# A change to a kernel

A Trainium2 kernel in raw Bass. Each change is traced through the code before it is run; then its result is given, and at the end why.

## The inputs

The reference program's inputs, by name, type and shape:

~~~text
x: float32 [64, 256, 256]
adj: int32 [256, 256]
L0_gnn_mlp1_w: float32 [256, 512]
L0_gnn_mlp1_b: float32 [512]
L0_gnn_mlp2_w: float32 [512, 256]
L0_gnn_mlp2_b: float32 [256]
L0_gnn_W_fc: float32 [512, 512]
L0_gnn_a_fc: float32 [1024, 1]
L0_gnn_W_hand: float32 [256, 256]
L0_gnn_a_hand: float32 [512, 1]
L0_ffn_attention_mask: float32 [8, 1, 1, 4096]
L0_ffn_wr: float32 [256, 1]
L0_ffn_br: float32 [1]
L0_ffn_w1: float32 [256, 1024]
L0_ffn_b1: float32 [1024]
L0_ffn_w2: float32 [1024, 256]
L0_ffn_b2: float32 [256]
L1_gnn_W: float32 [256, 256]
L1_gnn_a: float32 [512, 1]
L1_ffn_W_in: float32 [256, 1160]
L1_ffn_conv_w: float32 [640, 4]
L1_ffn_conv_b: float32 [640]
L1_ffn_dt_bias: float32 [8]
L1_ffn_A_log: float32 [8]
L1_ffn_D: float32 [8]
L1_ffn_norm_w: float32 [512]
L1_ffn_W_out: float32 [512, 256]
L1_ffn_W_lin: float32 [256, 256]
L1_ffn_b_lin: float32 [256]
~~~

## The kernel

This version passes the check below. Parts that the changes do not touch are left out, as marked.

~~~python
from contextlib import ExitStack
import numpy as np
import concourse.bass as bass
from concourse import mybir
ALU = mybir.AluOpType
ACT = mybir.ActivationFunctionType
F32 = mybir.dt.float32
I32 = mybir.dt.int32
AX_X = mybir.AxisListType.X
P = 128
EPS = 1e-5
ALPHA = 0.2
# ... lines 13 to 15 left out
STEPS = {
    "tensor": [
        ("b_res", 1), ("b_bcast", 1), ("q_ffn2", 2), ("b_pturn", 1), ("q_scatter", 2), ("b_att", 1),
        ("m_xbc_a", 3), ("a_turn", 0), ("m_xbc_b", 3), ("m_da", 3), ("g_turn", 2), ("a_mlp1.0", 0),
        ("g_proj", 2), ("a_mlp1.1", 0), ("g_bcast", 2), ("m_cum_col", 3), ("a_fc.0", 0), ("a_fc.1", 0),
        ("a_bcast", 0), ("m_cb", 3), ("g_pturn", 2), ("q_route", 1), ("m_xrow", 3), ("g_att", 2),
        ("a_att.0", 0), ("a_att.1", 0), ("q_gather", 1), ("q_ffn1.0", 1), ("m_y.0", 3), ("m_y.1", 3),
        ("a_uturn", 0), ("q_ffn1.1", 1), ("m_yturn", 3), ("a_mlp2", 0), ("m_out", 3), ("m_turn", 2),
        ("b_proj", 0), ("m_z", 2),
    ],
    "scalar": [
        ("b_proj", 1), ("m_z", 3), ("m_dt_exp", 3), ("b_exp", 1), ("b_pturn", 1), ("b_att", 1), ("b_elu_b", 1),
        ("a_turn", 0), ("m_xbc_a", 3), ("m_xbc_b", 3), ("g_turn", 2), ("g_proj", 2), ("a_mlp1", 0),
        ("m_silu", 3), ("g_exp", 2), ("g_pturn", 2), ("a_factors", 0), ("q_route", 1), ("a_fcol", 0),
        ("m_xrow", 3), ("m_decay.0", 3), ("g_att", 2), ("a_att", 0), ("q_gather", 1), ("m_decay.1", 3),
        ("a_elu_b", 0), ("m_yturn", 3), ("q_gelu_a", 1), ("m_gated", 3), ("a_mlp2", 0), ("m_turn", 2),
        ("q_gelu_c", 1),
    ],
    "vector": [
        ("q_ffn2", 2), ("b_proj", 1), ("a_stats", 0), ("b_mask", 1), ("b_lrelu", 1), ("b_max", 1),
        ("q_scatter", 2), ("m_gate", 3), ("b_pturn", 1), ("q_x2", 2), ("g_stats", 2), ("a_norm", 0),
# ... lines 37 to 50 stand in the diff
        ("a_load", 0), ("m_spread", 3), ("a_residual", 0), ("m_store", 3),
    ],
}
def log1p_coefficients(degree):
    nodes = (1 + np.cos(np.pi * (np.arange(64) + 0.5) / 64)) / 18
    root = np.sqrt(nodes)
    return [float(c) for c in np.polynomial.polynomial.polyfit(nodes, np.arctanh(root) / root, degree)]
def gnn_ffn_mamba_kernel(nc, x, adj, mlp1_w, mlp1_b, mlp2_w, mlp2_b, W_fc, a_fc, W_hand, a_hand,
                         wr, br, w1, b1, w2, b2, gW, ga, W_in, conv_w, conv_b, dt_bias, A_log, D_skip,
                         norm_w, W_out, W_lin, b_lin, out):
    B, N, D = x.shape
    H = mlp1_w.shape[1]
    F = w1.shape[1]
    DI = W_out.shape[0]
    NH = D_skip.shape[0]
    HD = DI // NH
    DS = (conv_w.shape[0] - DI) // 2
    TAPS = conv_w.shape[1]
    U = N // P
    KD = D // P
    KH = H // P
    KF = F // P
    KI = DI // P
    KX = KI + 1
    TOPK = max(1, int(0.5 * N)) - 1
    PAD = TAPS - 1
# ... lines 77 to 80 left out
    with ExitStack() as ctx:
        def sb(name, shape, dt=F32):
            return ctx.enter_context(nc.sbuf_tensor(name, shape, dt))
# ... lines 84 to 100 left out
        w_in = sb("w_in", [P, KD, W_in.shape[1]])
        w_conv = sb("w_conv", [P, KX, TAPS])
        c_conv = sb("c_conv", [P, KX])
# ... lines 104 to 172 left out
        rank = sb("rank", [P, U])
        pick = sb("pick", [P, U, P])
        pickT = sb("pickT", [P, N])
        selT = sb("selT", [P, KD, P])
        ga_ = sb("ga_", [P, KF, P])
        gsq = sb("gsq", [P, KF, P])
# ... lines 179 to 185 stand in the diff
        bT = sb("bT", [DS, N])
        cT = sb("cT", [DS, N])
        dt_raw = sb("dt_raw", [P, U * NH])
        dt_a = sb("dt_a", [P, U * NH])
        dt_e = sb("dt_e", [P, U * NH])
        dt_p = sb("dt_p", [P, U * NH])
# ... lines 192 to 196 left out
        cumcol = sb("cumcol", [P, U, NH])
        cumB = sb("cumB", [P, NH, N])
        dec0 = sb("dec0", [P, NH, N])
        dec1 = sb("dec1", [P, NH, P])
# ... lines 201 to 215 left out
        M0, M1, M2 = bank("M0"), bank("M1"), bank("M2")
        def two(b):
            return b[:, :].rearrange("p (u n) -> p u n", u=2)
        def rows1(half, u, extra=0):
            return (A0, A1)[u][:, 0:D + extra] if half == 0 else A2[:, u * D:(u + 1) * D]
        NAMES = """a_stats a_rstd a_xn a_xT_ps a_xT  q_stats q_rstd q_xn
            g_stats g_rstd g_xn g_xT_ps g_xT  m_stats m_rstd m_xn m_xT_ps m_xT
            o1_ps o1_ready h1_ps h1_a h1_b f1_ready fb_ps top_ready gcol_ready
            arg_ready args_ready fac_ready bd_ready low_ready p1_ready y1_ps r1_ready e1_ready e1m_ready
            e1x_ready u1_ready u1T_ps z1_ready o2_ps o2_ready x1_ready
            b_h_ps b_hp b_fc b_fb_ps b_sc b_lr b_nmax b_pr b_pT_ps b_pT b_rr b_y_ps b_ea b_eb b_ec b_ue
            res_ps v1_ready
            g_h_ps g_hp g_fc g_fb_ps g_sc g_lr g_nmax g_pr g_pT_ps g_pT g_rr g_y_ps g_ea g_eb g_ue
# ... lines 229 to 237 stand in the diff
        x0_loaded = sem("x0_loaded")
        cum_stored = sem("cum_stored")
        cum_spread = sem("cum_spread")
        out_stored = sem("out_stored")
# ... lines 242 to 248 stand in the diff
        a_gat_b = yg
        w_out_s = dec0[:, 0:KI, 0:D]
        w_outT = dec0[:, KI:KI + KD + 2, 0:D]
        w_lin_s = ygT[:, 0:KD, 0:D]
        a_log_s = dt_a[:, 0:NH]
        with nc.Block() as setup:
# ... lines 255 to 259 left out
            loads.append((adj_i.bitcast(I32), adj.rearrange("(u p) n -> p u n", p=P)))
# ... lines 261 to 274 left out
            loads.append((w_conv[:], conv_w.rearrange("(k p) t -> p k t", p=P)))
# ... lines 276 to 285 left out
            loads.append((c_conv[:], col(conv_b, KX)))
# ... lines 287 to 295 left out
            def _(sp):
                with nc.allow_non_contiguous_dma("parameters, once"):
                    for dst, src in loads:
                        sp.dma_start(dst, src).then_inc(LD, 16)
# ... lines 300 to 326 left out
            def _(v):
# ... lines 328 to 335 left out
                done(nc.vector.tensor_scalar(adj_f, adj_i.bitcast(I32), 0, None, ALU.is_gt))
                settle()
                done(nc.vector.tensor_scalar(mask0[:], adj_f, -1.0, NEG, ALU.add, ALU.mult))
                settle()
                done(nc.vector.tensor_reduce(rs["g"][:], adj_f, AX_X, ALU.add))
# ... lines 341 to 345 left out
                for u in range(U):
                    done(nc.vector.tensor_scalar(mask1[:, u, :], mask0[:, u, :], nmax["g"][:, u:u + 1], None, ALU.add))
# ... lines 348 to 365 left out
                for m in range(KD):
                    v.wait_ge(PEs, m + 1)
                    done(nc.vector.tensor_copy(w_outT[:, 2 * m:2 * m + 2, :].rearrange("p a n -> p (a n)"),
                                               (A0, A1)[m][:, :]))
                v.wait_ge(PEs, KD + 1)
                for t in range(KI):
# ... lines 372 to 378 stand in the diff
                act.wait_ge(LD, 16 * len(loads))
                nc.scalar.activation(dt_e[:, 0:NH], a_log_s, ACT.Exp).then_inc(AC, 1)
            @setup.tensor
            def _(pe):
                pe.wait_ge(LD, 16 * len(loads))
                pe.wait_ge(PL, 3)
# ... lines 385 to 391 left out
                for t in range(KI):
                    for m in range(KD):
                        last = nc.tensor.matmul((M0, M1)[t // 2][:, (t % 2) * D:(t % 2 + 1) * D],
# ... lines 395 to 397 left out
        def turns(eng, name, steps):
# ... lines 399 to 401 left out
            def turn(t):
                for step, lag in order:
                    b = t - lag
                    if not (isinstance(b, int) and not 1 <= b <= B):
# ... lines 406 to 412 left out
        def parts(name, step, count):
            return {f"{name}.{i}": lambda b, i=i: step(b, i) for i in range(count)}
        def nth(b, per, i):
            return b * per - (per - i)
        def before(eng, semaphore, b):
            if not (isinstance(b, int) and b < 2):
                eng.wait_ge(semaphore, b - 1)
        block = ctx.enter_context(nc.Block())
        @block.sync
        def _(sp):
            def a_load(b):
                before(sp, S["a_xn"], b)
                sp.dma_start(x_in[:], x[b - 1].rearrange("(u p) d -> p u d", p=P)).then_inc(x_loaded, 16)
            def a_residual(b):
                before(sp, S["x1_ready"], b)
                sp.dma_start(x0[:], x[b - 1].rearrange("(u p) d -> p u d", p=P)).then_inc(x0_loaded, 16)
            def m_spread(b):
# ... lines 430 to 432 left out
                sp.dma_start(cumB[:], cum_dram.partition_broadcast(P)).then_inc(cum_spread, 16)
# ... lines 434 to 440 left out
        def _(pool):
# ... lines 442 to 444 left out
            def gate(semaphore, b, part=0):
                after(semaphore, b)
                c = GATES.setdefault((semaphore.name, part), len(GATES))
                nc.gpsimd.tensor_tensor(gate_cols[:, c:c + 1], ones[:, 0:1], ones[:, 0:1], ALU.add)
            def rstd_of(k):
                def step(b):
                    after(S[f"{k}_stats"], nth(b, 2, 2))
                    nc.gpsimd.tensor_tensor(var[k][:], mv[k][:, :, 1], epsilon[:], ALU.add).then_inc(S[f"{k}_rstd"], 1)
                    after(S[f"{k}_rstd"], nth(b, 2, 1))
                    nc.gpsimd.tensor_tensor(rstd[k][:], var[k][:], power[:], ALU.pow).then_inc(S[f"{k}_rstd"], 1)
                return step
            def a_elu_a(b):
                gate(S["e1_ready"], b)
                nc.gpsimd.tensor_scalar(e1m[:], e1[:], 1.0, None, ALU.min).then_inc(S["e1m_ready"], 1)
            def clip(k):
                def step(b):
                    gate(S[f"{k}_ea"], b)
                    nc.gpsimd.tensor_scalar(eb[k][:], ea[k][:], 1.0, None, ALU.min).then_inc(S[f"{k}_eb"], 1)
                return step
            def q_turn(b):
                if not (isinstance(b, int) and b < 2):
                    gate(S["x2_ready"], b - 1)
                after(S["q_xn"], b)
                nc.gpsimd.tensor_tensor(xs[:], x1[:], xn["q"][:], ALU.add).then_inc(S["xs_ready"], 1)
            def q_gelu_b(b):
                gate(S["gsq_ready"], b)
                nc.gpsimd.tensor_scalar(gpl[:], gsq[:], GELU_CUBE, 1.0, ALU.mult, ALU.add).then_inc(S["gpl_ready"], 1)
            def m_turn(b):
                if not (isinstance(b, int) and b < 2):
                    gate(out_stored, 16 * (b - 1))
                after(S["m_xn"], b)
                nc.gpsimd.tensor_tensor(x3b[:], x3[:], c_lin[:, None, :].to_broadcast([P, U, D]),
                                        ALU.add).then_inc(S["x3b_ready"], 1)
            def m_dt(b):
                after(S["dt_copied"], b)
                nc.gpsimd.tensor_tensor(dt_a[:], dt_raw[:], c_dt[:, :, :].rearrange("p u h -> p (u h)"),
                                        ALU.add).then_inc(S["dt_a_ready"], 1)
            CHAIN = 13
            def m_dt_log(b):
                gate(S["dt_e_ready"], b)
                w = dt_w
                links = [
                    lambda: nc.gpsimd.tensor_tensor(w[0][:], dt_e[:], twos[:], ALU.add),
# ... lines 488 to 491 left out
                    lambda: nc.gpsimd.tensor_tensor(w[5][:], w[4][:], log_c[:, 3, :], ALU.add),
                    lambda: nc.gpsimd.tensor_tensor(w[6][:], w[5][:], w[3][:], ALU.mult),
                    lambda: nc.gpsimd.tensor_tensor(w[7][:], w[6][:], log_c[:, 2, :], ALU.add),
                    lambda: nc.gpsimd.tensor_tensor(w[8][:], w[7][:], w[3][:], ALU.mult),
                    lambda: nc.gpsimd.tensor_tensor(w[9][:], w[8][:], log_c[:, 1, :], ALU.add),
                    lambda: nc.gpsimd.tensor_tensor(w[10][:], w[9][:], w[3][:], ALU.mult),
                    lambda: nc.gpsimd.tensor_tensor(w[11][:], w[10][:], log_c[:, 0, :], ALU.add),
# ... lines 499 to 501 left out
                for i, link in enumerate(links):
                    if i:
                        pool.wait_ge(S["dt_chain"], nth(b, CHAIN, i))
                    link().then_inc(S["dt_chain"], 1)
                after(S["dt_chain"], b * CHAIN)
                nc.gpsimd.tensor_tensor(dt[:, :, :].rearrange("p u h -> p (u h)"), w[12][:], dt_p[:],
                                        ALU.add).then_inc(S["dt_ready"], 1)
            def m_da(b):
# ... lines 510 to 523 stand in the diff
                nc.gpsimd.tensor_tensor(xdt[:, :, :].rearrange("p u (h d) -> p (u h) d", h=NH), heads,
                                        dt8[:, :, :].rearrange("p u h -> p (u h)")[:, :, None]
                                        .to_broadcast([P, U * NH, HD]), ALU.mult).then_inc(S["xdt_ready"], 1)
                after(S["xdt_ready"], b)
                for u in range(U):
                    last = nc.gpsimd.tensor_tensor(xr[:, u, :].rearrange("p (h d) -> p h d", h=NH),
                                                   xr[:, u, :].rearrange("p (h d) -> p h d", h=NH),
                                                   d_row[:, :, None].to_broadcast([P, NH, HD]), ALU.mult)
                last.then_inc(S["dx_ready"], 1)
            def m_rms(b):
                gate(S["ss_ready"], b)
                nc.gpsimd.tensor_scalar(ms[:], ss[:], 1.0 / DI, 4.0 * EPS, ALU.mult, ALU.add)\
                    .then_inc(S["rms_ready"], 1)
                after(S["rms_ready"], nth(b, 2, 1))
                nc.gpsimd.tensor_tensor(rms[:], ms[:], power[:], ALU.pow).then_inc(S["rms_ready"], 1)
# ... lines 539 to 545 stand in the diff
            def evac_T(k, src):
                def step(b):
                    act.wait_ge(S[f"{k}_xT_ps"], b)
                    nc.scalar.copy(xT[k][:], two(src)).then_inc(S[f"{k}_xT"], 1)
                return step
            def a_mlp1(b):
                for ps, i, m0 in ((A1, 1, 0), (A2, 2, 2)):
                    act.wait_ge(S["o1_ps"], nth(b, 2, i))
                    for m in (m0, m0 + 1):
                        last = nc.scalar.activation(o1T[:, m, :], ps[:, (m - m0) * N:(m - m0 + 1) * N], ACT.Relu,
                                                    bias=c_mlp1[:, m:m + 1])
                last.then_inc(S["o1_ready"], 1)
            def a_fcol(b):
                act.wait_ge(S["f1_ready"], b)
                for u in range(U):
                    last = nc.scalar.activation(h1[:, u, 0, 0:D], (A0, A1)[u][:, 0:D], ACT.Identity, bias=1.0)
                last.then_inc(S["h1_a"], 1)
            def a_factors(b):
                act.wait_ge(S["gcol_ready"], b)
                nc.scalar.activation(bcol[:], gcol[:], ACT.Exp)
                nc.scalar.activation(dcol[:], gcol[:], ACT.Exp, scale=ALPHA).then_inc(S["bd_ready"], 1)
                act.wait_ge(S["args_ready"], b)
                nc.scalar.activation(fac[:], args[:], ACT.Exp).then_inc(S["fac_ready"], 1)
                act.wait_ge(S["fac_ready"], b)
                act.wait_ge(S["bd_ready"], b)
                for u in range(U):
                    last = nc.scalar.activation(low[:, u, :], fac[:, 1, :], ACT.Copy, scale=dcol[:, u:u + 1])
                last.then_inc(S["low_ready"], 1)
            def a_att(b):
                act.wait_ge(S["r1_ready"], b)
                for half in range(H // D):
                    act.wait_ge(S["y1_ps"], nth(b, 2, half + 1))
                    for u in range(U):
                        last = nc.scalar.activation(e1[:, u, half * D:(half + 1) * D], rows1(half, u), ACT.Exp,
                                                    bias=-1.0, scale=r1[:, u:u + 1])
                last.then_inc(S["e1_ready"], 1)
            def a_elu_b(b):
                act.wait_ge(S["e1m_ready"], b)
                nc.scalar.activation(e1x[:], e1m[:], ACT.Exp, bias=-1.0).then_inc(S["e1x_ready"], 1)
            def a_mlp2(b):
                act.wait_ge(S["o2_ps"], b)
                for m in range(KD):
                    last = nc.scalar.activation(o2T[:, m, :], A1[:, m * N:(m + 1) * N], ACT.Relu,
                                                bias=c_mlp2[:, m:m + 1])
                last.then_inc(S["o2_ready"], 1)
            def proj(k, banks):
                def step(b):
                    act.wait_ge(S[f"{k}_fc"], b)
                    for u in range(U):
                        last = nc.scalar.activation(hp[k][:, u, :], banks[u][:, 0:D], ACT.Identity, bias=1.0)
                    last.then_inc(S[f"{k}_hp"], 1)
                return step
            def softmax(k):
                def step(b):
                    act.wait_ge(S[f"{k}_nmax"], b)
                    for u in range(U):
                        last = nc.scalar.activation(pr[k][:, u, :], lr[k][:, u, :], ACT.Exp,
                                                    bias=nmax[k][:, u:u + 1], accum_out=rs[k][:, u:u + 1])
                    last.then_inc(S[f"{k}_pr"], 1)
                return step
            def pturn(k, ps):
                def step(b):
                    act.wait_ge(S[f"{k}_pT_ps"], b)
                    nc.scalar.copy(pT[k][:], two(ps)).then_inc(S[f"{k}_pT"], 1)
                return step
            def elu_exp(k, ps):
                def step(b):
                    act.wait_ge(S[f"{k}_y_ps"], b)
                    act.wait_ge(S[f"{k}_rr"], b)
                    for u in range(U):
                        last = nc.scalar.activation(ea[k][:, u, :], two(ps)[:, u, :], ACT.Exp, bias=-1.0,
                                                    scale=rr[k][:, u:u + 1])
                    last.then_inc(S[f"{k}_ea"], 1)
                return step
            def b_elu_b(b):
                act.wait_ge(S["b_eb"], b)
                nc.scalar.activation(ec[:], eb["b"][:], ACT.Exp, bias=-1.0).then_inc(S["b_ec"], 1)
            def q_route(b):
                act.wait_ge(S["w_ps"], b)
                nc.scalar.activation(wrow[:], Q0[:, 0:N], ACT.Identity, bias=c_route[:, 0:1])\
                    .then_inc(S["wrow_ready"], 1)
            def q_gather(b):
                act.wait_ge(S["sel_ps"], b)
                nc.scalar.copy(pickT[:], Q0[:, 0:N])
                nc.scalar.copy(selT[:], Q0[:, N:].rearrange("p (k r) -> p k r", k=KD)).then_inc(S["sel_ready"], 1)
            def q_gelu_a(b):
                act.wait_ge(S["ga_ready"], b)
                nc.scalar.activation(gsq[:], ga_[:], ACT.Square).then_inc(S["gsq_ready"], 1)
# ... lines 634 to 647 stand in the diff
                act.wait_ge(S["dt_abs"], b)
                nc.scalar.activation(dt_p[:], dt_a[:], ACT.Relu)
                nc.scalar.activation(dt_e[:], dt_w[13][:], ACT.Exp, scale=-1.0).then_inc(S["dt_e_ready"], 1)
            def m_silu(b):
                act.wait_ge(S["conv"], nth(b, 3, 3))
                before(act, S["ss_ready"], b)
                nc.scalar.activation(th[:], acc[:], ACT.Tanh, scale=0.5).then_inc(S["th_ready"], 1)
            def m_z(b):
                for u in range(U):
                    act.wait_ge(S["z_ps"], nth(b, 3, u + 1))
                    last = nc.scalar.copy(dt_raw[:, u * NH:(u + 1) * NH], (M1, M0)[u][:, D:D + NH])
                    if u == U - 1:
                        last.then_inc(S["dt_copied"], 1)
                    nc.scalar.activation(tz[:, u, 0:D], (M1, M0)[u][:, 0:D], ACT.Tanh, scale=0.5)\
                        .then_inc(S["tz_ready"], 1)
                act.wait_ge(S["z_ps"], nth(b, 3, 3))
                nc.scalar.activation(tz[:, :, D:], two(M2), ACT.Tanh, scale=0.5).then_inc(S["tz_ready"], 1)
            def m_xrow(b):
                for u in range(U):
                    act.wait_ge(S["xr_ps"], nth(b, 2, u + 1))
# ... lines 668 to 676 stand in the diff
                    last = nc.scalar.activation(ysq[:, u, :], yg[:, u, :], ACT.Square, accum_out=ss[:, u:u + 1])
                last.then_inc(S["ss_ready"], 1)
            def m_yturn(b):
                for i, ps in ((1, M0), (2, M1)):
                    act.wait_ge(S["yT_ps"], nth(b, 2, i))
                    last = nc.scalar.copy(ygT[:, 2 * i - 2:2 * i, :], two(ps))
                last.then_inc(S["yT_ready"], 1)
            turns(nc.scalar, "scalar", dict(
                a_turn=evac_T("a", A0), g_turn=evac_T("g", Q0), m_turn=evac_T("m", M0),
                a_mlp1=a_mlp1, a_fcol=a_fcol, a_factors=a_factors, a_att=a_att, a_elu_b=a_elu_b, a_mlp2=a_mlp2,
                b_proj=proj("b", (A0, A2)), g_proj=proj("g", (Q0, Q1)),
                b_exp=softmax("b"), g_exp=softmax("g"), b_pturn=pturn("b", A2), g_pturn=pturn("g", Q1),
# ... lines 689 to 691 left out
                **parts("m_decay", m_decay, 2), m_xrow=m_xrow, m_gated=m_gated, m_yturn=m_yturn))
        @block.vector
        def _(v):
            def stats(k, src, ready):
                def step(b):
                    v.wait_ge(*((x_loaded, 16 * b) if ready is None else (S[ready], b)))
                    for u in range(U):
                        last = nc.vector.bn_stats(bn[k][:, u, :], src[:, u, :])
                    last.then_inc(S[f"{k}_stats"], 1)
                    v.wait_ge(S[f"{k}_stats"], nth(b, 2, 1))
# ... lines 702 to 706 left out
            def norm(k, src):
                def step(b):
                    v.wait_ge(S[f"{k}_rstd"], nth(b, 2, 2))
                    for u in range(U):
                        last = nc.vector.tensor_scalar(xn[k][:, u, :], src[:, u, :], mv[k][:, u, 0:1],
                                                       rstd[k][:, u:u + 1], ALU.subtract, ALU.mult)
                    last.then_inc(S[f"{k}_xn"], 1)
                return step
            def a_fc(b):
                v.wait_ge(S["h1_ps"], nth(b, 2, 1))
                nc.vector.tensor_scalar(h1[:, :, 1, 0:D], two(A2), 1.0, None, ALU.add).then_inc(S["h1_b"], 1)
            def a_fcol(b):
                v.wait_ge(S["h1_ps"], nth(b, 2, 2))
# ... lines 720 to 722 left out
            def a_maxima(b):
# ... lines 724 to 726 left out
                nc.vector.tensor_scalar(arg[:], A2[:, 0:N], top[:, 0:1], 1.0 - ALPHA, ALU.add, ALU.mult)\
                    .then_inc(S["arg_ready"], 1)
                nc.vector.tensor_scalar(gcol[:], f1[:, :, 1], top[:, 0:1], None, ALU.subtract)\
# ... lines 730 to 734 left out
            def a_probs(b):
# ... lines 736 to 740 left out
            def a_att(b):
                v.wait_ge(S["y1_ps"], nth(b, 2, 1))
# ... lines 743 to 745 left out
            def a_elu_c(b):
# ... lines 747 to 754 left out
            def a_uturn(b):
                for i, ps, c in ((1, A2, 0), (2, A0, 2)):
                    v.wait_ge(S["u1T_ps"], nth(b, 2, i))
                    last = nc.vector.scalar_tensor_tensor(out=z1T[:, c:c + 2, :].rearrange("p c n -> p (c n)"), in0=ps[:, :],
                                                   scalar=-1.0, in1=o1T[:, c:c + 2, :].rearrange("p c n -> p (c n)"),
                                                          op0=ALU.add, op1=ALU.add)
# ... lines 761 to 768 left out
            def mask(k, ps, m):
                def step(b):
                    v.wait_ge(S[f"{k}_fb_ps"], b)
                    for u in range(U):
                        last = nc.vector.scalar_tensor_tensor(out=sc[k][:, u, :], in0=m[:, u, :],
                                                              scalar=fc[k][:, u, 0:1], in1=ps[:, N:2 * N],
                                                              op0=ALU.add, op1=ALU.add)
# ... lines 776 to 794 left out
            def elu_max(k, ps, e, ready):
                def step(b):
                    v.wait_ge(S[ready], b)
                    for u in range(U):
                        last = nc.vector.scalar_tensor_tensor(out=ue[k][:, u, :], in0=two(ps)[:, u, :],
# ... lines 800 to 803 left out
            def b_x1(b):
                v.wait_ge(S["b_ue"], b)
                v.wait_ge(S["res_ps"], b)
                nc.vector.scalar_tensor_tensor(out=v1[:, :, :].rearrange("p u d -> p (u d)"), in0=A1[:, :], scalar=-1.0,
                                               in1=ue["b"][:, :, :].rearrange("p u d -> p (u d)"), op0=ALU.add,
                                               op1=ALU.add).then_inc(S["v1_ready"], 1)
                v.wait_ge(S["v1_ready"], b)
                v.wait_ge(x0_loaded, 16 * b)
                before(v, S["xs_ready"], b)
                nc.vector.scalar_tensor_tensor(out=x1[:], in0=v1[:], scalar=0.0, in1=x0[:], op0=ALU.max, op1=ALU.add)\
                    .then_inc(S["x1_ready"], 1)
            def g_x3(b):
                v.wait_ge(S["g_ue"], b)
                before(v, S["x3b_ready"], b)
                nc.vector.scalar_tensor_tensor(out=x3[:], in0=ue["g"][:], scalar=-1.0, in1=x2[:], op0=ALU.add,
                                               op1=ALU.add).then_inc(S["x3_ready"], 1)
# ... lines 820 to 826 left out
            def q_route_col(b):
# ... lines 828 to 833 left out
            def q_rank(b):
                v.wait_ge(S["wcol_ready"], b)
                spare = gsq[:, :, :].rearrange("p (a c) r -> p a (c r)", a=4)
                for u in range(U):
                    nc.vector.tensor_scalar(spare[:, 2 * u, :], wrow[:], wcol[:, u:u + 1], None,
                                            ALU.is_gt, ALU.add, accum_out=above[:, u:u + 1])
# ... lines 840 to 845 left out
                nc.vector.tensor_tensor(rank[:], above[:], ties[:], ALU.add).then_inc(S["rank_ready"], 1)
# ... lines 847 to 850 left out
            def q_gelu_a(b):
                for i, ps, k in ((1, Q0, 0), (2, Q1, KF // 2)):
                    v.wait_ge(S["up_ps"], nth(b, 2, i))
                    last = nc.vector.tensor_tensor(ga_[:, k:k + KF // 2, :], ps[:, :].rearrange("p (k r) -> p k r", r=P),
                                                   c_up[:, k:k + KF // 2, None].to_broadcast([P, KF // 2, P]), ALU.add)
# ... lines 856 to 859 left out
            def q_ffn2(b):
                v.wait_ge(S["gt_ready"], b)
                nc.vector.scalar_tensor_tensor(out=gl[:], in0=gt[:], scalar=1.0, in1=ga_[:], op0=ALU.add, op1=ALU.mult)\
                    .then_inc(S["gl_ready"], 1)
            def q_scatter(b):
                v.wait_ge(S["yff_ps"], b)
                nc.vector.tensor_tensor(yff[:], Q0[:, 0:D], c_down[:], ALU.add).then_inc(S["yff_ready"], 1)
            def q_x2(b):
                v.wait_ge(S["sc_ps"], b)
                v.wait_ge(S["xs_ready"], b)
                for u in range(U):
                    last = nc.vector.scalar_tensor_tensor(out=x2[:, u, :], in0=two(Q1)[:, u, :], scalar=wcol[:, u:u + 1],
# ... lines 872 to 886 stand in the diff
                c = acc
                nc.vector.scalar_tensor_tensor(out=xc[:, 0:KI, :], in0=th[:, 0:KI, :], scalar=1.0, in1=c[:, 0:KI, :],
                                               op0=ALU.add, op1=ALU.mult)
                nc.vector.scalar_tensor_tensor(out=bT[:], in0=th[0:DS, KI, :], scalar=1.0, in1=c[0:DS, KI, :],
                                               op0=ALU.add, op1=ALU.mult)
                nc.vector.scalar_tensor_tensor(out=cT[:], in0=th[DS:, KI, :], scalar=1.0, in1=c[DS:, KI, :],
# ... lines 893 to 904 stand in the diff
            def m_gate(b):
                for i, (cols, z) in enumerate(((tz[:, 0, 0:D], M1[:, 0:D]), (tz[:, 1, 0:D], M0[:, 0:D]),
                                               (tz[:, :, D:], two(M2)))):
                    v.wait_ge(S["tz_ready"], nth(b, 3, i + 1))
# ... lines 909 to 927 stand in the diff
                nc.vector.tensor_tensor(xr[:, u, :], (M1, M2)[u][:, :], xr[:, u, :], ALU.add)\
                    .then_inc(S["ysum"], 1)
                v.wait_ge(S["ysum"], nth(b, 2, u + 1))
                nc.vector.tensor_tensor(yg[:, u, :], xr[:, u, :], gz[:, u, :], ALU.mult)\
                    .then_inc(S["yg_ready"], 1)
            def m_out(b):
                v.wait_ge(S["out_ps"], b)
                v.wait_ge(S["rms_ready"], nth(b, 2, 2))
                v.wait_ge(S["x3b_ready"], b)
                for u in range(U):
                    last = nc.vector.scalar_tensor_tensor(out=x4[:, u, :], in0=two(M2)[:, u, :], scalar=rms[:, u:u + 1],
                                                          in1=x3b[:, u, :], op0=ALU.mult, op1=ALU.add)
                last.then_inc(S["x4_ready"], 1)
            turns(nc.vector, "vector", dict(
                a_stats=stats("a", x_in, None), q_stats=stats("q", x1, "x1_ready"),
                g_stats=stats("g", x2, "x2_ready"), m_stats=stats("m", x3, "x3_ready"),
                a_norm=norm("a", x_in), q_norm=norm("q", x1), g_norm=norm("g", x2), m_norm=norm("m", x3),
                a_fc=a_fc, a_fcol=a_fcol, a_maxima=a_maxima, a_probs=a_probs, a_att=a_att, a_elu_c=a_elu_c,
                a_uturn=a_uturn, b_proj=fcol("b", (A0, A2)), g_proj=fcol("g", (Q0, Q1)), b_mask=mask("b", A0, mask0),
                g_mask=mask("g", Q0, mask1), b_lrelu=lrelu("b"), g_lrelu=lrelu("g"),
                b_max=rowmax("b"), g_max=rowmax("g"), b_pturn=rowsum("b"),
                g_pturn=rowsum("g"), b_elu_c=elu_max("b", A2, ec, "b_ec"), g_elu_b=elu_max("g", Q1, eb["g"], "g_eb"),
                b_x1=b_x1, g_x3=g_x3, q_route=q_route, q_route_col=q_route_col, q_rank=q_rank,
# ... lines 951 to 957 stand in the diff
            def spread_column(row, column):
                return nc.tensor.transpose(row, column.to_broadcast([P, P]), ident[:])
            def turn_rows(k, ps, freed=None):
                def step(b):
                    pe.wait_ge(S[f"{k}_xn"], b)
                    if freed is not None:
                        before(pe, S[freed], b)
                    for c in range(KD):
                        for u in range(U):
                            last = nc.tensor.transpose(ps[:, c * N + u * P:c * N + (u + 1) * P],
# ... lines 968 to 970 left out
            def a_mlp1(b, i):
                pe.wait_ge(S["a_xT"], b)
                before(pe, S[("v1_ready", "b_ue")[i]], b)
                ps, m0 = ((A1, 0), (A2, 2))[i]
                for m in (m0, m0 + 1):
                    for k in range(KD):
                        last = nc.tensor.matmul(ps[:, (m - m0) * N:(m - m0 + 1) * N],
# ... lines 978 to 996 left out
            def a_att(b, half):
# ... lines 998 to 1005 left out
            def a_uturn(b):
                pe.wait_ge(S["u1_ready"], b)
                for ps, c0 in ((A2, 0), (A0, 2)):
                    for c in (c0, c0 + 1):
                        for u in range(U):
                            last = nc.tensor.transpose(ps[:, (c - c0) * N + u * P:(c - c0) * N + (u + 1) * P],
# ... lines 1012 to 1020 left out
            def proj(k, ready, src, w, banks):
                def step(b):
                    pe.wait_ge(S[ready], b)
                    for u in range(U):
                        for c in range(KD):
                            last = nc.tensor.matmul(banks[u][:, 0:D + 2], src[:, c, u * P:(u + 1) * P], w[:, c, :],
# ... lines 1027 to 1029 left out
            def bcast(k, ps):
                def step(b):
                    pe.wait_ge(S[f"{k}_hp"], b)
                    for u in range(U):
                        last = spread_column(ps[:, N + u * P:N + (u + 1) * P], fc[k][:, u, 1:2])
# ... lines 1035 to 1043 left out
            def pturn(k, ps):
                def step(b):
                    pe.wait_ge(S[f"{k}_pr"], b)
                    for j in range(U):
                        for u in range(U):
                            last = nc.tensor.transpose(ps[:, j * N + u * P:j * N + (u + 1) * P],
# ... lines 1050 to 1052 left out
            def att(k, ps):
                def step(b):
                    pe.wait_ge(S[f"{k}_pT"], b)
                    pe.wait_ge(S[f"{k}_hp"], b)
                    for u in range(U):
                        for j in range(U):
                            last = nc.tensor.matmul(ps[:, u * D:(u + 1) * D], pT[k][:, j, u * P:(u + 1) * P],
# ... lines 1060 to 1062 left out
            def q_route(b):
                pe.wait_ge(S["wsum_ready"], b)
                before(pe, S["g_sc"], b)
# ... lines 1066 to 1077 left out
            def q_ffn1(b, i):
                pe.wait_ge(S["sel_ready"], b)
                if i:
                    before(pe, S["g_ue"], b)
                ps, m0 = ((Q0, 0), (Q1, KF // 2))[i]
                for m in range(m0, m0 + KF // 2):
                    for c in range(KD):
                        last = nc.tensor.matmul(ps[:, (m - m0) * P:(m - m0 + 1) * P], w_up[:, c, m * P:(m + 1) * P],
# ... lines 1086 to 1098 left out
            def xbc_tile(ps, at, k):
                for c in range(KD):
                    last = nc.tensor.matmul(ps[:, at:at + N], w_in[:, c, X0 + k * P:X0 + (k + 1) * P], xT["m"][:, c, :],
                                            start=(c == 0), stop=(c == KD - 1))
                return last
            def m_xbc_a(b):
                pe.wait_ge(S["gz_ready"], nth(b, 3, 1))
                xbc_tile(M1, N, 4).then_inc(S["xbc_ps"], 1)
                pe.wait_ge(S["gz_ready"], nth(b, 3, 3))
                xbc_tile(M2, 0, 0)
                xbc_tile(M2, N, 1).then_inc(S["xbc_ps"], 1)
            def m_xbc_b(b):
                xbc_tile(M0, 0, 2)
                xbc_tile(M0, N, 3).then_inc(S["xbc_ps"], 1)
            def m_z(b):
                pe.wait_ge(S["m_xT"], b)
                for u in range(U):
                    for c in range(KD):
                        last = nc.tensor.matmul((M1, M0)[u][:, 0:D + NH], xT["m"][:, c, u * P:(u + 1) * P],
                                                w_in[:, c, Z0:Z0 + D + NH], start=(c == 0), stop=(c == KD - 1))
                    last.then_inc(S["z_ps"], 1)
                before(pe, S["x4_ready"], b)
                for u in range(U):
                    for c in range(KD):
                        last = nc.tensor.matmul(M2[:, u * D:(u + 1) * D], xT["m"][:, c, u * P:(u + 1) * P],
                                                w_in[:, c, Z1:Z1 + DI - D], start=(c == 0), stop=(c == KD - 1))
# ... lines 1125 to 1131 stand in the diff
            def m_cum_col(b):
                pe.wait_ge(S["cumT_ready"], b)
                for u in range(U):
                    last = nc.tensor.transpose(M1[:, u * P:(u + 1) * P], cumT[:, u * P:(u + 1) * P], ident[:])
                last.then_inc(S["cumc_ps"], 1)
            def m_cb(b):
                pe.wait_ge(S["xc_ready"], b)
                pe.wait_ge(S["cumcol_ready"], b)
                nc.tensor.matmul(M1[:, 0:N], bT[:, 0:P], cT[:, :], start=True, stop=True)
                nc.tensor.matmul(M1[:, N:N + P], bT[:, P:], cT[:, P:], start=True, stop=True).then_inc(S["cb_ps"], 1)
# ... lines 1142 to 1148 stand in the diff
                    last.then_inc(S["xr_ps"], 1)
            def m_y(b, u):
                pe.wait_ge(S["mix_ready"], nth(b, 2, u + 1))
                pe.wait_ge(S["xdt_ready"], b)
                for h in range(NH):
                    for s in range(u + 1):
                        lhsT = dec0[:, h, u * P:(u + 1) * P] if s == 0 else dec1[:, h, :]
                        last = nc.tensor.matmul((M1, M2)[u][:, h * HD:(h + 1) * HD], lhsT,
                                                xdt[:, s, h * HD:(h + 1) * HD], start=(s == 0), stop=(s == u))
                last.then_inc(S["y_ps"], 1)
            def m_yturn(b):
                pe.wait_ge(S["yg_ready"], nth(b, 2, 2))
                for ps, c0 in ((M0, 0), (M1, 2)):
                    for c in (c0, c0 + 1):
                        for u in range(U):
                            last = nc.tensor.transpose(ps[:, (c - c0) * N + u * P:(c - c0) * N + (u + 1) * P],
                                                       yg[:, u, c * P:(c + 1) * P], ident[:])
                    last.then_inc(S["yT_ps"], 1)
            def m_out(b):
                pe.wait_ge(S["yT_ready"], b)
                for u in range(U):
                    for c in range(KI):
                        last = nc.tensor.matmul(M2[:, u * D:(u + 1) * D], ygT[:, c, u * P:(u + 1) * P], w_comb[:, c, :],
                                                start=(c == 0), stop=(c == KI - 1))
                last.then_inc(S["out_ps"], 1)
            turns(nc.tensor, "tensor", dict(
                a_turn=turn_rows("a", A0, "b_sc"), g_turn=turn_rows("g", Q0),
                m_turn=turn_rows("m", M0, "yT_ready"), **parts("a_mlp1", a_mlp1, 2), **parts("a_fc", a_fc, 2),
                a_bcast=a_bcast, **parts("a_att", a_att, H // D), a_uturn=a_uturn,
                a_mlp2=a_mlp2, b_proj=proj("b", "o2_ready", o2T, w_hand, (A0, A2)),
                g_proj=proj("g", "g_xT", xT["g"], w_gat, (Q0, Q1)), b_res=b_res, b_bcast=bcast("b", A0),
                g_bcast=bcast("g", Q0), b_pturn=pturn("b", A2), g_pturn=pturn("g", Q1), b_att=att("b", A2),
                g_att=att("g", Q1), q_route=q_route, q_gather=q_gather, **parts("q_ffn1", q_ffn1, 2),
                q_ffn2=q_ffn2, q_scatter=q_scatter, m_xbc_a=m_xbc_a, m_xbc_b=m_xbc_b, m_z=m_z, m_da=m_da,
                m_cum_col=m_cum_col, m_cb=m_cb, m_xrow=m_xrow, **parts("m_y", m_y, U), m_yturn=m_yturn, m_out=m_out))
# ... lines 1184 to 1187 left out
def kernel(**inputs):
# ... lines 1189 to 1194 left out
    for name in _INS:
        a = _np.ascontiguousarray(inputs[name])
        arrays[f"in_{name}"] = a
        args.append(nc.dram_tensor(f"in_{name}", a.shape, _mybir.dt.from_np(a.dtype), kind="ExternalInput").ap())
    args.append(nc.dram_tensor("out_0", inputs["x"].shape, F32, kind="ExternalOutput").ap())
# ... lines 1200 to 1202 left out
~~~

## The check

Each version is built for the chip and then run in the instruction-level simulator with its race detector on. The run must end, and the outputs must be finite and agree with the reference within bounds. A version can fail by a data race, a semaphore race, a deadlock, NaN or inf, wrong values, a read of memory that it has not written, or a refusal by the build. The simulator fills memory that was never written with NaN and refuses most reads of bytes that still belong to an earlier tile.

## Change 1, to the kernel above

~~~diff
--- before.py
+++ after.py
@@ -37,14 +37,14 @@
         ("b_elu_c", 1), ("g_norm", 2), ("b_x1", 1), ("m_scan", 3), ("q_stats", 1), ("m_conv_b.0", 3),
         ("g_proj", 2), ("m_conv_b.1", 3), ("g_mask", 2), ("m_conv_b.2", 3), ("g_lrelu", 2), ("q_norm", 1),
         ("a_fc", 0), ("m_cum_col", 3), ("g_max", 2), ("m_silu", 3), ("a_fcol", 0), ("q_route", 1),
-        ("g_pturn", 2), ("a_maxima", 0), ("m_decay.0", 3), ("a_probs", 0), ("q_route_col", 1), ("m_cb", 3),
-        ("q_rank", 1), ("a_att", 0), ("m_decay.1", 3), ("m_mix.0", 3), ("m_mix.1", 3), ("a_elu_c", 0),
+        ("g_pturn", 2), ("a_maxima", 0), ("a_probs", 0), ("q_route_col", 1), ("m_cb", 3),
+        ("q_rank", 1), ("a_att", 0), ("m_mix.0", 3), ("m_mix.1", 3), ("a_elu_c", 0),
         ("g_elu_b", 2), ("m_y.0", 3), ("m_y.1", 3), ("a_uturn", 0), ("g_x3", 2), ("m_stats", 2),
         ("q_gelu_a", 1), ("m_norm", 2), ("q_gelu_b", 1), ("m_out", 3),
     ],
     "gpsimd": [
         ("m_dt", 3), ("a_norm", 0), ("m_dt_log", 3), ("b_elu_a", 1), ("g_norm", 2), ("m_da", 3),
-        ("m_conv_a", 3), ("q_norm", 1), ("q_turn", 1), ("m_xrow", 3), ("a_elu_a", 0), ("g_elu_a", 2),
+        ("q_norm", 1), ("q_turn", 1), ("m_xrow", 3), ("a_elu_a", 0), ("g_elu_a", 2),
         ("m_turn", 3), ("m_norm", 2), ("q_gelu_b", 1), ("m_rms", 3),
     ],
     "sync": [
@@ -179,7 +179,7 @@
         gpl = gq = gt = gl = gsq
         yff = sb("yff", [P, D])
         xs = sb("xs", [P, U, D])
-        xbc = sb("xbc", [P, KX, PAD + N])
+        bc_in = sb("bc_in", [P, PAD + N])
         acc = sb("acc", [P, KX, N])
         th = sb("th", [P, KX, N])
         xc = acc
@@ -229,9 +229,9 @@
             wsum_ready w_ps wrow_ready wcol_ready counts_ready rank_ready pick_ready sel_ps sel_ready
             up_ps ga_ready gsq_ready gpl_ready gq_ready gt_ready gl_ready yff_ps yff_ready sc_ps xs_ready
             x2_ready x3_ready
-            xbc_ps xbc_ready acc_ready conv th_ready xc_ready
+            xbc_ps acc_ready conv th_ready xc_ready
             dt_copied dt_a_ready dt_abs dt_e_ready dt_chain dt_ready dA_ps cumT_ready cumc_ps cumcol_ready
-            cb_ps cb_ready z_ps tz_ready gz_ready xr_ps xr_ready xdt_ready dx_ready decarg_ready dec_ready mix_ready
+            cb_ps cb_ready z_ps tz_ready gz_ready xr_ps xr_ready xdt_ready dx_ready dec0_ready dec1_ready mix_ready
             y_ps ysum yg_ready ss_ready da_ready rms_ready yT_ps yT_ready out_ps x3b_ready x4_ready"""
         S = {name: sem(name) for name in NAMES.split()}
         x_loaded = sem("x_loaded")
@@ -242,7 +242,7 @@
         consts = sem("consts")
         setup_sem = [sem(f"setup{i}") for i in range(5)]
         DV, PL, PEs, AC, LD = setup_sem
-        adj_i = xbc[:, 0:2, 0:N]
+        adj_i = acc[:, 0:2, :]
         adj_f = th[:, 0:2, :]
         a_fc_b = e1
         a_hand_b = u1
@@ -372,7 +372,7 @@
                     done(nc.vector.tensor_scalar(w_comb[:, t, :], (M0, M1)[t // 2][:, (t % 2) * D:(t % 2 + 1) * D],
                                                  n_col[:, t:t + 1], None, ALU.mult))
                 settle()
-                nc.vector.memset(xbc[:, :, 0:PAD], 0.0).then_inc(consts, 1)
+                nc.vector.memset(bc_in[:, 0:PAD], 0.0).then_inc(consts, 1)
             DV_TURNED = 2 + 3 + U + 2 * (KH + KD + KD) + 2 + 1 + U + KD
             @setup.scalar
             def _(act):
@@ -510,14 +510,6 @@
                 after(S["dt_ready"], b)
                 nc.gpsimd.tensor_tensor(dA[:], dt[:], a_row[:], ALU.mult)
                 nc.gpsimd.tensor_scalar(dt8[:], dt[:], 0.125, None, ALU.mult).then_inc(S["da_ready"], 1)
-            def m_conv_a(b):
-                for c, i in ((4, 1), (0, 2), (2, 3)):
-                    gate(S["xbc_ready"], nth(b, 3, i), i)
-                    for k in range(c, min(c + 2, KX)):
-                        last = nc.gpsimd.tensor_scalar(acc[:, k, :], xbc[:, k, PAD:PAD + N],
-                                                       w_conv[:, k, PAD:PAD + 1], c_conv[:, k:k + 1],
-                                                       ALU.mult, ALU.add)
-                last.then_inc(S["acc_ready"], 1)
             def m_xrow(b):
                 after(S["xr_ready"], b)
                 heads = xr[:, :, :].rearrange("p u (h d) -> p (u h) d", h=NH)
@@ -539,7 +531,7 @@
             turns(nc.gpsimd, "gpsimd", dict(
                 a_norm=rstd_of("a"), q_norm=rstd_of("q"), g_norm=rstd_of("g"), m_norm=rstd_of("m"),
                 a_elu_a=a_elu_a, b_elu_a=clip("b"), g_elu_a=clip("g"), q_turn=q_turn, q_gelu_b=q_gelu_b,
-                m_turn=m_turn, m_dt=m_dt, m_dt_log=m_dt_log, m_da=m_da, m_conv_a=m_conv_a, m_xrow=m_xrow,
+                m_turn=m_turn, m_dt=m_dt, m_dt_log=m_dt_log, m_da=m_da, m_xrow=m_xrow,
                 m_rms=m_rms))
         @block.scalar
         def _(act):
@@ -634,14 +626,23 @@
             def q_gelu_c(b):
                 act.wait_ge(S["gq_ready"], b)
                 nc.scalar.activation(gt[:], gq[:], ACT.Tanh, scale=GELU_SCALE).then_inc(S["gt_ready"], 1)
+            def first_tap(k, src):
+                return nc.scalar.activation(acc[:, k, :], src, ACT.Identity, bias=c_conv[:, k:k + 1],
+                                            scale=w_conv[:, k, PAD:PAD + 1])
             def m_xbc_a(b):
+                before(act, S["xc_ready"], b)
                 act.wait_ge(S["xbc_ps"], nth(b, 3, 1))
-                nc.scalar.copy(xbc[:, 4, PAD:], M1[:, N:2 * N]).then_inc(S["xbc_ready"], 1)
+                first_tap(4, M1[:, N:2 * N])
+                nc.scalar.copy(bc_in[:, PAD:], M1[:, N:2 * N]).then_inc(S["acc_ready"], 1)
+                if not (isinstance(b, int) and b < 2):
+                    act.wait_ge(S["xr_ps"], nth(b, 2, 0))
                 act.wait_ge(S["xbc_ps"], nth(b, 3, 2))
-                nc.scalar.copy(xbc[:, 0:2, PAD:], two(M2)).then_inc(S["xbc_ready"], 1)
+                first_tap(0, M2[:, 0:N])
+                first_tap(1, M2[:, N:]).then_inc(S["acc_ready"], 1)
             def m_xbc_b(b):
                 act.wait_ge(S["xbc_ps"], nth(b, 3, 3))
-                nc.scalar.copy(xbc[:, 2:4, PAD:], two(M0)).then_inc(S["xbc_ready"], 1)
+                first_tap(2, M0[:, 0:N])
+                first_tap(3, M0[:, N:]).then_inc(S["acc_ready"], 1)
             def m_dt_exp(b):
                 act.wait_ge(S["dt_a_ready"], b)
                 nc.scalar.activation(dt_w[13][:], dt_a[:], ACT.Abs).then_inc(S["dt_abs"], 1)
@@ -668,9 +669,14 @@
                     last = nc.scalar.copy(xr[:, u, :], (M2, M0)[u][:, :])
                 last.then_inc(S["xr_ready"], 1)
             def m_decay(b, i):
-                act.wait_ge(S["decarg_ready"], nth(b, 2, i + 1))
-                dec = (dec0, dec1)[i]
-                nc.scalar.activation(dec[:], dec[:], ACT.Exp).then_inc(S["dec_ready"], 1)
+                act.wait_ge(S["cumcol_ready"], b)
+                act.wait_ge(cum_spread, 16 * b)
+                if not (isinstance(b, int) and b < 2):
+                    act.wait_ge(S["y_ps"], nth(b, 2, 0))
+                dec, columns = ((dec0, cumB), (dec1, cumB[:, :, P:]))[i]
+                for h in range(NH):
+                    last = nc.scalar.activation(dec[:, h, :], columns[:, h, :], ACT.Exp, bias=cumcol[:, i, h:h + 1])
+                last.then_inc(S[("dec0_ready", "dec1_ready")[i]], 1)
             def m_gated(b):
                 for u in range(U):
                     act.wait_ge(S["yg_ready"], nth(b, 2, u + 1))
@@ -872,15 +878,19 @@
                                                           in1=xs[:, u, :], op0=ALU.mult, op1=ALU.add)
                 last.then_inc(S["x2_ready"], 1)
             def m_conv_b(b, i):
-                if i == 0:
-                    v.wait_ge(S["acc_ready"], b)
-                else:
+                if i:
                     v.wait_ge(S["conv"], nth(b, 3, i))
                 tap = PAD - 1 - i
-                for k in range(KX):
-                    last = nc.vector.scalar_tensor_tensor(out=acc[:, k, :], in0=xbc[:, k, tap:tap + N],
-                                                          scalar=w_conv[:, k, tap:tap + 1], in1=acc[:, k, :],
-                                                          op0=ALU.mult, op1=ALU.add)
+                late = PAD - tap
+                for part, tiles in ((1, ((4, None),)), (2, ((0, M2[:, 0:N]), (1, M2[:, N:]))),
+                                    (3, ((2, M0[:, 0:N]), (3, M0[:, N:])))):
+                    if i == 0:
+                        v.wait_ge(S["acc_ready"], nth(b, 3, part))
+                    for k, ps in tiles:
+                        src = bc_in[:, tap + late:tap + N] if ps is None else ps[:, 0:N - late]
+                        last = nc.vector.scalar_tensor_tensor(out=acc[:, k, late:], in0=src,
+                                                              scalar=w_conv[:, k, tap:tap + 1], in1=acc[:, k, late:],
+                                                              op0=ALU.mult, op1=ALU.add)
                 last.then_inc(S["conv"], 1)
             def m_silu(b):
                 v.wait_ge(S["th_ready"], b)
@@ -893,12 +903,13 @@
                                                op0=ALU.add, op1=ALU.mult).then_inc(S["xc_ready"], 1)
             def m_scan(b):
                 v.wait_ge(S["dA_ps"], b)
+                before(v, S["dec1_ready"], b)
                 nc.vector.tensor_tensor_scan(cumT[0:NH, :], ones[0:NH, :], M1[0:NH, 0:N], 0.0, ALU.mult, ALU.add)\
                     .then_inc(S["cumT_ready"], 1)
             def m_cum_col(b):
                 v.wait_ge(S["cumc_ps"], b)
-                nc.vector.tensor_copy(cumcol[:], M1[:, 0:U * P].rearrange("p (u h) -> p u h", u=U)[:, :, 0:NH])\
-                    .then_inc(S["cumcol_ready"], 1)
+                nc.vector.tensor_scalar(cumcol[:], M1[:, 0:U * P].rearrange("p (u h) -> p u h", u=U)[:, :, 0:NH], -1.0,
+                                        None, ALU.mult).then_inc(S["cumcol_ready"], 1)
             def m_cb(b):
                 v.wait_ge(S["cb_ps"], b)
                 nc.vector.tensor_tensor(cb[:], M1[:, 0:N + P], causal[:], ALU.mult).then_inc(S["cb_ready"], 1)
@@ -909,19 +920,12 @@
                     nc.vector.scalar_tensor_tensor(out=cols, in0=cols, scalar=1.0, in1=z, op0=ALU.add,
                                                    op1=ALU.mult).then_inc(S["gz_ready"], 1)
             def m_mix(b, i):
-                v.wait_ge(S["dec_ready"], nth(b, 2, i + 1))
+                v.wait_ge(S[("dec0_ready", "dec1_ready")[i]], b)
                 v.wait_ge(S["cb_ready"], b)
                 dec, c_b = ((dec0, cb[:, None, 0:N]), (dec1, cb[:, None, N:]))[i]
-                nc.vector.tensor_tensor(dec[:], dec[:], c_b.to_broadcast([P, NH, c_b.shape[-1]]), ALU.mult)\
+                nc.vector.scalar_tensor_tensor(out=dec[:], in0=dec[:], scalar=1.0,
+                                               in1=c_b.to_broadcast([P, NH, c_b.shape[-1]]), op0=ALU.min, op1=ALU.mult)\
                     .then_inc(S["mix_ready"], 1)
-            def m_decay(b, i):
-                v.wait_ge(S["cumcol_ready"], b)
-                v.wait_ge(cum_spread, 16 * b)
-                dec, columns = ((dec0, cumB), (dec1, cumB[:, :, P:]))[i]
-                for h in range(NH):
-                    last = nc.vector.tensor_scalar(dec[:, h, :], columns[:, h, :], cumcol[:, i, h:h + 1], 0.0,
-                                                   ALU.subtract, ALU.min)
-                last.then_inc(S["decarg_ready"], 1)
             def m_y(b, u):
                 v.wait_ge(S["dx_ready"], b)
                 v.wait_ge(S["y_ps"], nth(b, 2, u + 1))
@@ -951,7 +955,7 @@
                 q_gelu_a=q_gelu_a, q_gelu_b=q_gelu_b,
                 q_ffn2=q_ffn2, q_scatter=q_scatter, q_x2=q_x2, **parts("m_conv_b", m_conv_b, PAD), m_silu=m_silu,
                 m_scan=m_scan,
-                m_cum_col=m_cum_col, m_cb=m_cb, m_gate=m_gate, **parts("m_decay", m_decay, 2),
+                m_cum_col=m_cum_col, m_cb=m_cb, m_gate=m_gate,
                 **parts("m_mix", m_mix, 2), **parts("m_y", m_y, U), m_out=m_out))
         @block.tensor
         def _(pe):
@@ -1125,7 +1129,7 @@
                 last.then_inc(S["z_ps"], 1)
             def m_da(b):
                 pe.wait_ge(S["da_ready"], b)
-                pe.wait_ge(S["xbc_ready"], nth(b, 3, 1))
+                pe.wait_ge(S["acc_ready"], nth(b, 3, 1))
                 for u in range(U):
                     last = nc.tensor.transpose(M1[0:NH, u * P:(u + 1) * P], dA[:, u, :], ident[:])
                 last.then_inc(S["dA_ps"], 1)
@@ -1142,7 +1146,6 @@
             def m_xrow(b):
                 pe.wait_ge(S["xc_ready"], b)
                 for u in range(U):
-                    pe.wait_ge(S["xbc_ready"], nth(b, 3, u + 2))
                     for c in range(KI):
                         last = nc.tensor.transpose((M2, M0)[u][:, c * P:(c + 1) * P], xc[:, c, u * P:(u + 1) * P],
                                                    ident[:])
~~~

### Trace

1. Hunks in order.
- STEPS: VectorE loses `m_decay.0/1`; GpSimd loses `m_conv_a`.
- `xbc` is replaced by `bc_in` [P, PAD+N]; `adj_i` now aliases `acc[:, 0:2, :]`; the setup memset covers `bc_in[:, 0:PAD]`.
- Semaphores: `xbc_ready`, `decarg_ready`, `dec_ready` go; `dec0_ready`, `dec1_ready` come.
- ScalarE `m_xbc_a/b`: the first tap goes from M1, M2, M0 into `acc`; `acc_ready` rises 3 per batch.
- ScalarE `m_decay`: Exp of `cumB` with bias `cumcol`, into `dec0`/`dec1`.
- VectorE `m_conv_b`: reads `bc_in`, M2 and M0 directly.
- `m_scan` waits on `dec1_ready`; `m_cum_col` negates; `m_mix` applies min(.,1) and then multiplies.
- TensorE: `m_da` waits on `acc_ready`; `m_xrow` loses its `xbc_ready` waits.

2. Shapes. `two()` and the indices give U=2, N=256, KI=4, KX=5. Three `m_conv_b` parts give PAD=3. `bc_in` is smaller than `xbc`, so SBUF use falls.

3. Convolution values. For i=0,1,2, tap=2,1,0 and late=1,2,3. The old output t read x[t+tap-3], which is x[t-late]. The new code adds `ps[:, 0:N - late]` into `acc[:, k, late:]`, the same shift. For k=4, `bc_in[:, 3:tap+N]` holds x[0:N-late], with lengths 255, 254, 253 matching. The skipped columns only received zero padding. The first tap is Identity(w·x + c), equal to the GpSimd form. Each operation has at most one PSUM input.

4. `acc_ready` counts. The increments are 3b-2 (k=4 and `bc_in`), 3b-1 (k=0,1) and 3b (k=2,3). The waits `nth(b,3,part)` give 1,2,3 for b=1 and 4,5,6 for b=2. The first increment rides on the `bc_in` copy, behind `first_tap(4, ...)` on ScalarE's FIFO queue, the same last-instruction pattern as the other ScalarE steps. Counts agree.

5. Is `acc` overwritten while batch b-1 still reads it?
- `acc[:,4]` is last read by VectorE `m_silu`; `before(act, S["xc_ready"], b)` covers that.
- ScalarE's tanh read of `acc` precedes `th_ready`, hence `xc_ready`.
- `acc[:,0:4]` is `xc`, read by TensorE `m_xrow`. `nth(b,2,0)` = 2(b-1) on `xr_ps` covers both halves before `first_tap(0)`, and `m_xbc_b` follows on the same queue.
- `bc_in`, read by the convolution of b-1, is covered by conv → th_ready → xc_ready.

6. PSUM banks now read by VectorE.
- M2 and M0: ScalarE's reads end at the `acc_ready` value VectorE waits for, so the two engines never share a bank at once.
- The next TensorE write to M2 or M0 is `m_xrow`, behind `pe.wait_ge(S["xc_ready"], b)`, which follows `conv` = 3b through `th_ready`. The removed `xbc_ready` waits are implied by that chain.
- M1: `m_da` waits for 3b-2, after both ScalarE reads of M1. VectorE takes k=4 from `bc_in`, so `m_conv_b` does not touch M1 during `m_da` or `m_cum_col`.

7. `dec0`/`dec1` writes. `y_ps` ≥ 2(b-1) orders them after TensorE `m_y` of b-1, which itself waited on both `mix_ready` values. `m_mix` waits on `dec0_ready`/`dec1_ready` ≥ b, each raised once per batch. `cumB` is read after `cum_spread` ≥ 16b.

8. Are `cumcol` and `cumB` rewritten under ScalarE's reads?
- `cumcol` of b+1 follows `cumc_ps`, `cumT_ready` and `m_scan`, which waits `dec1_ready` ≥ b. `m_decay.0` precedes `m_decay.1` on ScalarE.
- The waits of `m_spread` are left out. It spreads the scan result of b+1, produced after that same wait. Had those lines named `decarg_ready`, the diff would show them.

9. Deadlock. Every new wait on b-1 values points to an earlier turn. Within a turn ScalarE `m_xbc_a/b` need only `xbc_ps`, which needs `gz_ready` from `m_gate`, early in VectorE's list. TensorE `m_da` follows `m_xbc_b` and needs only ScalarE's first increment. ScalarE `m_decay.0` needs `cumcol_ready`, from VectorE `m_cum_col` ahead of `m_silu`, and `m_decay.1` needs nothing new. VectorE `m_mix.1` waits for `m_decay.1`, behind ScalarE `g_att`, `a_att` and `q_gather`; the old `dec_ready` came from the same positions. No cycle is added.

10. Setup aliasing. `adj_i` in `acc[:,0:2,:]` has the same [P,2,256] shape. It is loaded and read in the setup block, as `xbc` was. The first write to `acc` comes at batch 1, after a long chain that passes through VectorE. `dec0` held `w_out_s`; its first ScalarE write follows `cumcol_ready` from VectorE's main block.

11. Range of the new Exp. The old argument was min(cum[t] − cum[s], 0), clamped before Exp. The new argument is cumB[t] + (−cum[s]) with no clamp. `a_row` derives from exp(`A_log`), and the old clamp makes sense only if cum falls along the sequence. So for t < s the argument is positive, up to the whole decay: cum[0] − cum[127] in `dec0` (s in 0..127) and cum[128] − cum[255] in `dec1`.

12. Does it overflow? fp32 exp exceeds its range above about 88.7, so over 127 steps a mean |dt·A| above 0.70 suffices. `dt` is a softplus of a projection plus `dt_bias`; softplus(0) is 0.693. With |A| near 1, a head sits at the border; with |A| of 2 or more on any head, the argument passes 170. The input values are not printed, so this rests on ordinary Mamba parameters, where A grows over the heads. The clamp ahead of Exp in the passing code guarded exactly this. Under those parameters `dec[:, h, :]` receives +inf in the masked triangle.

13. Does the inf survive? `m_mix` computes min(dec, 1)·cb. min(+inf, 1) = 1, and `causal` has zeroed `cb` there, giving 0. Where t ≥ s the value is at most 1 and equals the old one. The final output is therefore finite and correct, while `dec0` and `dec1` hold inf between ScalarE `m_decay` and VectorE `m_mix`. The Trainium skill, ScalarE: Activation LUTs, states that out-of-range inputs are clamped; it does not say whether the simulated result is inf or the largest finite value, nor whether an intermediate inf stops a run.

14. Weighing. Steps 4 to 10 close every ordering question; the riskiest new access, VectorE's reads of M2 and M0 against `m_xrow`, is closed by the `xc_ready` wait. Steps 3 and 13 leave the final values unchanged. The one open fault is the unclamped Exp, which is independent of schedule and would be met in batch 1's `m_decay.0`. It depends on the input magnitudes and on inf along the way being counted as a failure. The forecast is a failure by inf in `dec0`, with a pass as the close alternative.

Verdict before the run: it produces NaN or inf (chance of passing: 45 in 100).

### Result

The version produced NaN or inf.

~~~text
NonfiniteError: dt.float32@cumB_set:[[2048, 128], [1, 256]]_acted has 8128 nonfinite elements, 24.8046875%
~~~

## Trying a fix

Steps 11 and 12 found it. The input `cumB`, 256 columns wide, points to `dec0`; 8128 is 128·127/2, the entire t < s triangle of one head, so even neighbouring steps overflow the unclamped Exp. A repair must clamp ahead of Exp, still on ScalarE.

~~~diff
--- before.py
+++ after.py
@@ -233,4 +233,5 @@
             dt_copied dt_a_ready dt_abs dt_e_ready dt_chain dt_ready dA_ps cumT_ready cumc_ps cumcol_ready
             cb_ps cb_ready z_ps tz_ready gz_ready xr_ps xr_ready xdt_ready dx_ready dec0_ready dec1_ready mix_ready
+            decarg_ready
             y_ps ysum yg_ready ss_ready da_ready rms_ready yT_ps yT_ready out_ps x3b_ready x4_ready"""
         S = {name: sem(name) for name in NAMES.split()}
@@ -676,6 +677,10 @@
                 dec, columns = ((dec0, cumB), (dec1, cumB[:, :, P:]))[i]
                 for h in range(NH):
-                    last = nc.scalar.activation(dec[:, h, :], columns[:, h, :], ACT.Exp, bias=cumcol[:, i, h:h + 1])
-                last.then_inc(S[("dec0_ready", "dec1_ready")[i]], 1)
+                    last = nc.scalar.activation(dec[:, h, :], columns[:, h, :], ACT.Relu, bias=cumcol[:, i, h:h + 1],
+                                                scale=-1.0)
+                last.then_inc(S["decarg_ready"], 1)
+                act.wait_ge(S["decarg_ready"], nth(b, 2, i + 1))
+                nc.scalar.activation(dec[:], dec[:], ACT.Exp, scale=-1.0)\
+                    .then_inc(S[("dec0_ready", "dec1_ready")[i]], 1)
             def m_gated(b):
                 for u in range(U):
@@ -909,6 +914,6 @@
             def m_cum_col(b):
                 v.wait_ge(S["cumc_ps"], b)
-                nc.vector.tensor_scalar(cumcol[:], M1[:, 0:U * P].rearrange("p (u h) -> p u h", u=U)[:, :, 0:NH], -1.0,
-                                        None, ALU.mult).then_inc(S["cumcol_ready"], 1)
+                nc.vector.tensor_copy(cumcol[:], M1[:, 0:U * P].rearrange("p (u h) -> p u h", u=U)[:, :, 0:NH])\
+                    .then_inc(S["cumcol_ready"], 1)
             def m_cb(b):
                 v.wait_ge(S["cb_ps"], b)
~~~

Relu of `cumcol` minus `cumB` is the negated old clamped argument, so Exp with scale -1.0 stays between 0 and 1. The sign needs `cumcol` unnegated. `decarg_ready` rises twice per batch, matching `nth(b, 2, i + 1)`, and orders the in-place Exp behind Relu; the semaphore total returns to that of the passing kernel. The remaining risk is a race the first fault hid, in the PSUM reads of `m_conv_b` or the left-out waits of `m_spread`. Chance of passing: 85 in 100.

The patched version passed the check.

The run confirms that clamping ahead of Exp cures the overflow. It does not prove the count, sign and wait of the patch separately, and the patched version was not run on a chip. The patch gives up the fused subtract-and-Exp and the negated `cumcol`. It leaves `op0=ALU.min` in `m_mix`, now redundant. "still on ScalarE" follows the change's aim; curing the overflow only needs the clamp ahead of Exp.

## Why change 1 failed

The deciding rule comes from the message: a nonfinite activation result stops the run, whatever follows it. Before the change, `ALU.subtract, ALU.min` against 0.0 in VectorE `m_decay` kept every argument of Exp at or below zero.

On a chip, min(dec, 1) times the masked `cb` would likely discard these elements, so only the checker objects (not run). The Trainium skill, ScalarE activation tables, sends large inputs to a saturation cubic.

The trace in hindsight. Step 11 decided it by finding the clamp gone from ahead of Exp.

Step 9 is false in "needs only ScalarE's first increment": `m_da` also has `pe.wait_ge(S["da_ready"], b)`, an old wait that changes nothing here.

Step 12 rested on guessed inputs; the result settles that overflow occurs, likely far beyond the 0.70 threshold it computed. Step 13's doubt is settled too: a nonfinite activation result stops the run even where it is only intermediate. Its claim of a correct final output is not run. Steps 8 and 10 leaned on left-out lines (`m_spread`, the setup block); the patched version leaves those places unchanged and passes.

To carry over. When a change moves a clamp from before an Exp to after it, work out the largest argument over the masked elements too: an overflow there stops the simulator run even if a later min and mask would remove it.
